# A change to a kernel

A Trainium2 kernel in raw Bass. Each change is traced through the code before it is run; then its result is given, and at the end why.

## The inputs

From the reference program:

~~~python
kernel_name = 'mk_vit_tower_d1_tok_img512_r4_383f45'
~~~

The reference program's inputs, by name, type and shape:

~~~text
x: float32 [128, 3, 224, 224]
L0_tok_W: float32 [128, 2352]
L0_tok_b: float32 [128]
L0_tok_class_token: float32 [1, 128]
L0_tok_pos_embed: float32 [65, 128]
L0_attn_in_proj_w: float32 [128, 128]
L0_attn_conv_v_w: float32 [64, 1, 3]
L0_attn_conv_hs_w: float32 [64, 1, 3]
L0_attn_hs_proj_w: float32 [24, 64]
L0_attn_dt_proj_w: float32 [64, 8]
L0_attn_dt_proj_b: float32 [64]
L0_attn_A_log: float32 [64, 8]
L0_attn_D_param: float32 [64]
L0_attn_out_proj_w: float32 [128, 128]
L0_ffn_w_gating: float32 [128, 6]
L0_ffn_gamma: float32 [128]
L0_ffn_w1: float32 [6, 128, 512]
L0_ffn_w2: float32 [6, 512, 128]
~~~

## The kernel

This version passes the check below. Parts that the changes do not touch are left out, as marked.

~~~python
import concourse.bass as bass
from concourse import mybir
from concourse.alu_op_type import AluOpType as ALU
from contextlib import ExitStack
F32 = mybir.dt.float32
I32 = mybir.dt.int32
ACT = mybir.ActivationFunctionType
AX = mybir.AxisListType
ds = bass.ds
B, C, IMG = 128, 3, 224
NP, PATCH = 8, 28
K = C * PATCH * PATCH
D = 128
L = NP * NP + 1
G = 2
GB = B // G
HB = GB // 2
NS = 8
CH = D // 2
E = 6
# ... lines 21 to 23 left out
NC = (L - 1) // CL
# ... lines 25 to 28 left out
TT = 4
NT = 1 + NC * TT
NX = 40
LW = L * HB
XW = LW // 5
SD = 2
NSC = 32 // SD
SEQ = SD * NS
# ... lines 37 to 41 left out
RW = D + 2
NO_TOKEN = 1 << 20
T_TM, T_CM, T_IN = 5, 12, 17
NSP = 3
NU = 10
def tower(nc, x_main, x_rem, w_main, w_rem, tok_b, cls, pos, w_in, cw_v, cw_h, w_hs, w_dt, b_dt,
          a_log, d_par, w_out, w_gate, gamma, w1, w2, consts, out):
    ctx = ExitStack()
    with ctx:
        def sb(name, shape, dt=F32):
            return ctx.enter_context(nc.sbuf_tensor(name, shape, dt))
        def sem(name):
            return ctx.enter_context(nc.semaphore(name))
# ... lines 55 to 62 left out
        lhs_xd = sb("lhs_xd", [128, 128])
        lhs_dt = sb("lhs_dt", [128, 128])
        wo = sb("wo", [128, 4, D])
        wg = sb("wg", [128, E])
        atab = sb("atab", [128, 32 * NS])
        hT = sb("hT", [128, G * NC, TT, RW])
        hC = sb("hC", [128, G, RW])
        stage_a = sb("stage", [128, 2, CW])
        xn_a = sb("xn", [128, 2, TT, D])
        h2s_a = sb("h2s", [128, 2, TT, D])
        xnT_a = sb("xnT", [128, 2, CW])
# ... lines 74 to 76 left out
        stage, xn, h2s, xnT, bst, mv, ln = ([t[:, q] for q in range(2)] for t in (stage_a, xn_a, h2s_a, xnT_a, bst_a, mv_a, ln_a))
# ... lines 78 to 80 left out
        vh = sb("vh", [128, 2, L + 2, HB])
        vz = sb("vz", [128, LW])
        uz = sb("uz", [128, LW])
        deltaT = sb("deltaT", [128, LW])
        duT = sb("duT", [128, LW])
        xdT = sb("xdT", [128, LW])
        yT = sb("yT", [128, LW])
        tA = sb("tA", [128, 2, SEQ * L])
        tB = sb("tB", [128, 2, SEQ * L])
# ... lines 90 to 93 left out
        rt = sb("rt", [128, 6, NT * E])
# ... lines 95 to 100 left out
        ps = [ctx.enter_context(nc.psum_tensor(f"ps{i}", [128, 512], F32)) for i in range(8)]
# ... lines 102 to 104 left out
        psG = ps[7]
        xsd = nc.dram_tensor("expert_scratch", [G * NX * 128, RW], F32).ap()
        flat_ring = ring[:, :, :].rearrange("p a b -> p (a b)")
        w1_sb = flat_ring[:, 0:E * H]
        w2_sb = flat_ring[:, E * H:2 * E * H]
        o = 2 * E * H
        assert o + NU * (RW + D) <= SLOTS * SK * CW
        xs_sb = flat_ring[:, o:o + NU * RW].rearrange("p (a b) -> p a b", a=NU)
        ys_sb = flat_ring[:, o + NU * RW:o + NU * (RW + D)].rearrange("p (a b) -> p a b", a=NU)
        hid = [hid_a[:, 0, :], hid_a[:, 1, :]]
        hidT = [hidT_a[:, 0, :], hidT_a[:, 1, :]]
# ... lines 116 to 121 stand in the diff
        bcol, clscol, b2col, dcol, gcol, onecol, clsp = (col[:, i:i + 1] for i in (0, 1, 2, 3, 4, 5, 6))
        cwv, cwh = col[:, 8:11], col[:, 11:14]
        s_const = sem("s_const")
# ... lines 125 to 139 left out
        s_rstd = sem("s_rstd")
        s_xn = sem("s_xn")
        s_cm = sem("s_cm")
        s_xnT = sem("s_xnT")
        s_vh = sem("s_vh")
        s_vh_out = sem("s_vh_out")
        s_conv = sem("s_conv")
        s_silu = sem("s_silu")
        s_pm = sem("s_pm")
        s_pm_out = sem("s_pm_out")
# ... lines 150 to 155 stand in the diff
        s_op = sem("s_op")
        s_op_out = sem("s_op_out")
        s_h2 = sem("s_h2")
        s_h2_st = [sem(f"s_h2_st{i}") for i in range(2)]
        s_lg = sem("s_lg")
        s_lg_out = sem("s_lg_out")
        s_xnn = sem("s_xnn")
        s_mask = sem("s_mask")
        s_dl = sem("s_dl")
        s_ex = sem("s_ex")
# ... lines 166 to 168 left out
        s_xs = [sem(f"s_xs{i}") for i in range(NU // 2)]
# ... lines 170 to 177 left out
        s_add = [sem(f"s_add{i}") for i in range(NU // 2)]
        NCONST = 16 * 13
        block = ctx.enter_context(nc.Block())
        def over_chunks(eng, body, group_start):
            for g in range(G):
                group_start(g)
                body(NC * g, 0, g, 0)
                body(NC * g + 1, 1, g, 1)
# ... lines 186 to 191 stand in the diff
        def _(sp):
            n = 0
            def load(dst, src):
                sp.dma_start(dst, src).then_inc(s_const, 16)
            def constants():
# ... lines 197 to 201 left out
                for half in range(2):
# ... lines 203 to 207 left out
            def chunk(c, h, g, first):
                for s in range(SLOTS):
                    if not (g == 0 and first == 0):
                        sp.wait_ge(s_ring_used, (SLOTS + 1) * (c - 1) + s + 1)
                    sp.dma_start(ring[:, s, :], x_main[ds(c, 1), s, :, :].rearrange("o p f -> (o p) f")).then_inc(s_slot[s], 16)
# ... lines 213 to 216 left out
                sp.dma_start(ring_rem[:, h, :], x_rem[ds(c, 1), :, :].rearrange("o p f -> (o p) f")).then_inc(s_rem[h], 16)
            over_chunks(sp, chunk, lambda g: None)
            sp.wait_ge(s_ring_used, (SLOTS + 1) * G * NC)
            sp.dma_start(w1_sb.rearrange("p (e h) -> p e h", e=E), w1).then_inc(s_ew, 16)
            sp.dma_start(w2_sb.rearrange("p (e c d) -> p (e c) d", e=E, c=H // 128), w2).then_inc(s_ew, 16)
            for g in range(G):
                og = out[g * GB:(g + 1) * GB, 1:L, :].rearrange("b (j t r) d -> j r b t d", t=TT, r=2)
                for j in range(9):
                    m = 9 * g + j
                    sp.wait_ge(s_h2, m + 1)
                    if j == 0:
                        sp.dma_start(out[g * GB:(g + 1) * GB, 0, :], h2s[m % 2][0:GB, 0, :]).then_inc(s_h2_st[m % 2], 32)
                    else:
                        for r in range(2):
                            sp.dma_start(og[j - 1, r], h2s[m % 2][GB * r:GB * r + GB, :, :]).then_inc(s_h2_st[m % 2], 16)
                xs_v = xsd[g * NX * 128:(g + 1) * NX * 128, :].rearrange("(n t p) d -> n p t d", t=2, p=128)
                sp.wait_ge(s_scat, 16 * NT * (g + 1))
                for q in range(NU // 2):
                    if g > 0:
                        sp.wait_ge(s_add[q], 32 * (NX // NU) * g)
                    sp.dma_start(xs_sb[:, 2 * q:2 * q + 2, :], xs_v[q]).then_inc(s_xs[q], 16)
                with sp.Fori(1, NX // NU) as i:
                    for q in range(NU // 2):
                        sp.wait_ge(s_add[q], i * 32 + 32 * (NX // NU) * g)
                        sp.dma_start(xs_sb[:, 2 * q:2 * q + 2, :],
                                     xs_v[ds(i * (NU // 2) + q, 1)].rearrange("o p t d -> (o p) t d")).then_inc(s_xs[q], 16)
            for q in range(NU // 2):
                sp.wait_ge(s_add[q], 32 * (NX // NU) * G)
        @block.tensor
        def _(pe):
# ... lines 247 to 265 left out
            def to_channels(widths, q):
                for t, w in enumerate(widths):
                    m = pe.transpose(psB[:, t * 128:t * 128 + w], xn[q][0:w, t, :], ident[0:w, 0:w])
                m.then_inc(s_cm, 1)
            def in_proj(n, width):
                pe.wait_ge(s_xnT, n + 1)
                if not (type(n) is int and n == 0):
                    pe.wait_ge(s_vh_out, n)
# ... lines 274 to 280 left out
            def unit_1(n, c):
                pe.wait_ge(s_tok_out, c + 1)
                pe.wait_ge(s_xn, n)
                to_tokens(stage[0], [128] * TT)
            def unit_2(n):
                pe.wait_ge(s_xn, n + 1)
                pe.wait_ge(s_xnT, n)
                to_channels([128] * TT, 0)
            def scan_projection(g, i):
                k = 10 * g + i
                if k >= 2:
# ... lines 292 to 298 stand in the diff
                if g > 0 or first >= 2:
                    pe.wait_ge(s_tok_out, c - 1)
                for t in range(KT):
                    if t == T_TM:
                        if g == 0 and first == 0:
                            pe.wait_ge(s_const, NCONST)
                            pe.wait_ge(s_init, 3)
                            to_tokens(hC[:, 0, :], [128])
# ... lines 307 to 327 left out
            pe.wait_ge(s_silu, 1)
            chunk(NC + 2, 0, 1, 2, {**{1 + k: k for k in range(5)}, **{7 + k: 5 + k for k in range(5)}})
            chunk(NC + 3, 1, 1, 3)
            with pe.Fori(NC // 2 + 2, NC) as i:
# ... lines 332 to 336 left out
            def out_step(g, i):
                m = 9 * g + i
                if i < 9:
                    nl, off = (1, 0) if i == 0 else (CL, (1 + CL * (i - 1)) * HB)
                    if m >= 2:
# ... lines 342 to 371 stand in the diff
                    if k % 2 == 0:
                        pe.wait_ge(s_xs[k // 2], (s - k) // NU * 16 + 16 * (NX // NU * g + 1) if type(s) is int
                                   else experts["pass"] * 16 + 16 * (NX // NU * g + 1))
                    if not (type(a) is int and a < 2):
                        pe.wait_ge(s_xp_out, a - 1)
                    pe.transpose(ps[k % 2][:, 0:128], xs_sb[:, k, 0:D], ident).then_inc(s_xp, 1)
                if do[1]:
                    b, q = a - 1, (k + 1) % 2
                    e = pe.value_load(texp[0:1, g, ds(s - 1, 1)], min_val=0, max_val=(E - 1) * H)
                    experts[(k - 1) % NU] = e
                    pe.wait_ge(s_xp_out, b + 1)
                    if not (type(b) is int and b < 2):
                        pe.wait_ge(s_hid, b - 1)
                    pe.matmul(ps[2 + q][:, :], xeT[q], w1_sb[:, ds(e, H)], start=True, stop=True).then_inc(s_up, 1)
                if do[2]:
                    b, q = a - 2, k % 2
                    pe.wait_ge(s_hid, b + 1)
                    if not (type(b) is int and b < 2):
                        pe.wait_ge(s_ht_out, b - 1)
                    for c in range(4):
                        mm = pe.transpose(ps[4 + q][:, c * 128:c * 128 + 128], hid[q][:, c * 128:c * 128 + 128], ident)
                    mm.then_inc(s_ht, 1)
                if do[3]:
                    b, q = a - 3, (k + 1) % 2
                    e = experts.get((k - 3) % NU)
                    if e is None:
                        e = pe.value_load(texp[0:1, g, ds(s - 3, 1)], min_val=0, max_val=(E - 1) * H)
                    pe.wait_ge(s_ht_out, b + 1)
                    if not (type(b) is int and b < 2):
                        pe.wait_ge(s_dn_out, b - 1)
                    for c in range(4):
                        mm = pe.matmul(ps[6 + q][:, 0:D], hidT[q][:, c * 128:c * 128 + 128],
                                       w2_sb[:, ds(e + c * D, D)], start=(c == 0), stop=(c == 3))
                    mm.then_inc(s_dn, 1)
            for g in range(G):
# ... lines 407 to 424 stand in the diff
                with pe.Fori(1, NX // NU) as i:
                    ex = {"pass": i}
                    for k in range(NU):
                        expert_step(g, i * NU + k, k, (1, 1, 1, 1), ex)
                ex = {}
                for k in range(3):
                    expert_step(g, NX + k, k, (0, k < 1, k < 2, 1), ex)
        @block.scalar
        def _(act):
            def ld(dst, src):
                act.dma_start(dst, src).then_inc(s_const_a, 16)
# ... lines 436 to 452 left out
            nc.scalar.drain()
            nc.scalar.mul(atab[:, :], atab[:, :], -1.0)
            nc.scalar.mul(b2col, b2col, 2.0).then_inc(s_init_a, 1)
            def norm(n, widths, src, q=0):
                act.wait_ge(s_rstd, n + 1)
                for t, w in enumerate(widths):
                    i = nc.scalar.activation(xn[q][0:w, t, :], src[0:w, t * D:(t + 1) * D], ACT.Identity,
                                             bias=ln[q][0:w, 3, t:t + 1], scale=ln[q][0:w, 2, t:t + 1])
                i.then_inc(s_xn, 1)
            def copy_cm(n, w, q=0):
                act.wait_ge(s_cm, n + 1)
                nc.scalar.activation(xnT[q][:, 0:w], psB[:, 0:w], ACT.Copy).then_inc(s_xnT, 1)
            def unit(n, dst, w):
                act.wait_ge(s_vh, n + 1)
                nc.scalar.activation(dst, psV[:, :].rearrange("p (k f) -> p k f", k=2)[:, :, 0:w], ACT.Copy).then_inc(s_vh_out, 1)
# ... lines 468 to 470 left out
            nc.scalar.drain()
# ... lines 472 to 474 left out
            def unit_of(c, g, first):
                if first == 0:
                    pos0 = (2 + CL * (NC - 1)) * HB
                else:
                    if first == 1 and g == 1:
                        act.wait_ge(s_conv, 1)
# ... lines 481 to 483 left out
            def chunk(c, h, g, first):
                if not (g == 0 and first == 0):
                    norm(c, [128] * TT, psA)
                    copy_cm(c, CW)
                    unit_of(c, g, first)
                copy_hT(c)
            def copy_hT(c):
                act.wait_ge(s_tok_out, c + 1)
                nc.scalar.activation(hT[:, ds(c, 1), :, 0:D].rearrange("p o t f -> p (o t) f"),
                                     stage[0].rearrange("p (t f) -> p t f", t=TT), ACT.Copy).then_inc(s_hT, 1)
            zf = tA[:, :, :].rearrange("p a b -> p (a b)")
# ... lines 495 to 504 stand in the diff
                        nc.scalar.activation(yT[:, sl], psM[(10 * g + i) % 2][:, 0:XW], ACT.Copy).then_inc(s_pm_out, 1)
# ... lines 506 to 521 stand in the diff
                zv = xsd.bitcast(I32).rearrange("(p r) d -> p (r d)", p=128)
                FW = G * NX * RW
                for o1 in range(0, FW, 1024):
                    w = min(1024, FW - o1)
                    act.dma_start(zv[:, o1:o1 + w], fill[:, 0:w]).then_inc(s_zero, 16)
            nc.scalar.drain()
# ... lines 528 to 530 left out
            with act.Fori(1, NC // 2) as i:
                chunk(i * 2, 0, 0, 2)
                chunk(i * 2 + 1, 1, 0, 2)
            fill_scratch()
            chunk(NC, 0, 1, 0)
            chunk(NC + 1, 1, 1, 1)
# ... lines 537 to 545 stand in the diff
            copy_hT(c)
            chunk(NC + 3, 1, 1, 3)
            decay(0, 0)
            decay(1, 1)
            with act.Fori(NC // 2 + 2, NC) as i:
                for k in range(2):
                    c, ks = i * 2 + k, i * (2 * NSP) + (NSP * k + 2 - (NC // 2 + 2) * 2 * NSP)
                    norm(c, [128] * TT, psA)
                    copy_cm(c, CW)
                    decay(ks, (NSP * k) % 2)
                    unit_of(c, 1, 4)
                    decay(ks + 1, (NSP * k + 1) % 2)
                    copy_hT(c)
                    decay(ks + 2, (NSP * k) % 2)
            norm(16, [128] * TT, psA)
            copy_cm(16, CW)
            unit(16, vhf[:, :, (2 + CL * (NC - 1)) * HB:(2 + CL * NC) * HB], CL * HB)
            for ks in range(4 * NSP + 2, NSC):
# ... lines 564 to 583 stand in the diff
                    act.wait_ge(s_xp, a + 1)
                    nc.scalar.activation(xeT[k % 2], ps[k % 2][:, 0:128], ACT.Copy, scale=gcol).then_inc(s_xp_out, 1)
                if do[1]:
                    q = (k + 1) % 2
                    act.wait_ge(s_up, a)
                    nc.scalar.activation(hid[q], ps[2 + q][:, :], ACT.Gelu).then_inc(s_hid, 1)
                if ht and do[2]:
# ... lines 591 to 618 stand in the diff
        def _(dve):
            def dr():
                nc.vector.drain()
            nc.vector.memset(lhs_xd[:, :], 0.0)
            nc.vector.memset(lhs_dt[:, :], 0.0)
# ... lines 624 to 626 left out
            dr()
# ... lines 628 to 633 left out
            nc.vector.tensor_tensor(clsp, clscol, posT[:, 0:1], ALU.mult).then_inc(s_init, 1)
            dr()
            nc.vector.tensor_copy(hC[:, :, 0:128], col[:, 6:7].rearrange("p (o f) -> p o f", o=1).broadcast_to([128, G, 128])).then_inc(s_init, 1)
            def stats(n, widths, src, q=0):
                for t, w in enumerate(widths):
                    nc.vector.bn_stats(bst[q][0:w, t, :], src[0:w, t * D:(t + 1) * D])
                dr()
                for t, w in enumerate(widths):
                    i = nc.vector.bn_aggr(mv[q][0:w, t, :], bst[q][0:w, t, :])
                i.then_inc(s_stat, 1)
            def unit_stats(c):
                dve.wait_ge(s_tm, c + 1)
                stats(c, [128] * TT, psA)
            def chunk(c, h, g, first):
                if not (g == 0 and first == 0):
                    unit_stats(c)
                evacuate(c, h, g)
            def evacuate(c, h, g):
# ... lines 652 to 654 left out
                pv = posT[:, ds(c * CL + (1 - g * NC * CL), CL)].rearrange("p (l o) -> p l o", o=1).broadcast_to([128, CL, GB])
                nc.vector.scalar_tensor_tensor(
# ... lines 657 to 677 stand in the diff
            def scan_prep(g):
                dve.wait_ge(s_sp, g + 1)
                nc.vector.tensor_scalar(duT[:, :], ef, 1.0, -1.0, ALU.add, ALU.add)
                dr()
                nc.vector.tensor_tensor(duT[:, :], ef, duT[:, :], ALU.subtract)
                dr()
                nc.vector.tensor_tensor(duT[:, :], duT[:, :], deltaT[:, :], ALU.add)
                dr()
# ... lines 686 to 720 stand in the diff
            chunk(0, 0, 0, 0)
            chunk(1, 1, 0, 1)
            with dve.Fori(1, NC // 2) as i:
                chunk(i * 2, 0, 0, 2)
# ... lines 725 to 731 stand in the diff
            prep_xd(0)
            evacuate(NC + 2, 0, 1)
# ... lines 734 to 736 left out
            with dve.Fori(NC // 2 + 2, NC) as i:
                for k in range(2):
                    unit_stats(i * 2 + k)
                    for j in range(NSP * k, NSP * k + NSP):
                        o1 = j - (NC // 2 + 2) * 2 * NSP
                        scan(i * (2 * NSP) + o1, j % 2, i * (2 * NSP * SD) + o1 * SD)
                    evacuate(i * 2 + k, k, 1)
            dve.wait_ge(s_tm, 17)
            stats(16, [128] * TT, psA)
            for ks in range(4 * NSP, NSC):
                scan(ks, ks % 2, ks * SD)
# ... lines 748 to 753 stand in the diff
                    if m >= 2:
                        dve.wait_ge(s_tm, m + 16)
                    if i == 0:
                        nc.vector.tensor_tensor(stage[m % 2][:, 0:w], psT[m % 2][:, 0:w], hC[:, g, 0:w], ALU.add).then_inc(s_op_out, 1)
                    else:
# ... lines 759 to 780 stand in the diff
            def over_e(ap):
                return ap.rearrange("p (t o) -> p t o", o=1).broadcast_to([128, NT, E])
            def route(g):
                e8 = cst[:, C_E8:C_E8 + E]
                e8b = e8.rearrange("p (o e) -> p o e", o=1).broadcast_to([128, NT, E])
                dr()
                nc.vector.tensor_reduce(r1[:, 0, :], lg[:, :, :], AX.X, ALU.max)
                dr()
                nc.vector.tensor_tensor(v3(1), lg[:, :, :], over_e(r1[:, 0, :]), ALU.is_ge)
                nc.vector.tensor_tensor(v3(2), lg[:, :, :], over_e(r1[:, 0, :]), ALU.subtract).then_inc(s_dl, 1)
# ... lines 791 to 797 left out
                nc.vector.memset(rt[GB:128, 0, 0:E], 0.0).then_inc(s_mask, 1)
                dve.wait_ge(s_ex, g + 1)
# ... lines 800 to 855 left out
                dr()
                nc.vector.tensor_scalar(slot[:, g, :], r1[:, 7, :], float(g * NX * 128), None, ALU.add).then_inc(s_route, 1)
            def expert_step(g, s, k, do, ht):
                a = s + g * NX
                if ht and do[0]:
                    dve.wait_ge(s_ht, a - 1)
                    nc.vector.tensor_copy(hidT[k % 2], ps[4 + k % 2][:, :]).then_inc(s_ht_out, 1)
                if do[1]:
                    j = (k - 3) % NU
                    dve.wait_ge(s_dn, a - 2)
# ... lines 866 to 890 stand in the diff
                    scan_end(1)
        @block.gpsimd
        def _(pool):
            def norm(n, nt, second, q=0):
                pool.wait_ge(s_stat, n + 1)
                v = slice(0, nt)
                ln, mv = ln_a[:, q], mv_a[:, q]
                nc.gpsimd.tensor_tensor(ln[:, 0, v], mv[:, v, 1], epsT[:, v], ALU.add)
                nc.gpsimd.tensor_scalar(ln[:, 1, v], mv[:, v, 0], -1.0, None, ALU.mult)
                nc.gpsimd.drain()
                nc.gpsimd.tensor_tensor(ln[:, 2, v], ln[:, 0, v], mhalf[:, v], ALU.pow)
                nc.gpsimd.drain()
                i = nc.gpsimd.tensor_tensor(ln[:, 3, v], ln[:, 1, v], ln[:, 2, v], ALU.mult)
                if second:
                    nc.gpsimd.tensor_tensor(ln[:, 4, v], ln[:, 2, v], ln[:, 2, v], ALU.mult)
                    nc.gpsimd.drain()
                    nc.gpsimd.tensor_tensor(ln[:, 4, v], ln[:, 4, v], mv[:, v, 1], ALU.mult)
                    nc.gpsimd.drain()
                    nc.gpsimd.tensor_scalar(ln[:, 4, v], ln[:, 4, v], EPS, None, ALU.add)
                    nc.gpsimd.drain()
                    i = nc.gpsimd.tensor_tensor(ln[:, 5, v], ln[:, 4, v], mhalf[:, v], ALU.pow)
                i.then_inc(s_rstd, 1)
            dv = deltaT[:, :].rearrange("p (l d) -> p d l", d=32)
# ... lines 914 to 920 stand in the diff
                    r = nc.gpsimd.tensor_tensor(t4[:, i, :, 1:L], d1, a1, ALU.mult)
                r.then_inc(s_expo, 1)
            last_token = nc.gpsimd.to_reg(B * L - 1)
            pool.wait_ge(s_init, 1)
            norm(0, 1, False)
            norm(1, TT, False)
            with pool.Fori(2, NC) as n:
                norm(n, TT, False)
            for n in range(NC, NC + 4):
                norm(n, TT, False)
# ... lines 931 to 943 left out
            for g in range(G):
# ... lines 945 to 949 left out
                for t in range(NT):
                    src = hC[0:GB, g, :] if t == 0 else hT[:, NC * g + (t - 1) // TT, (t - 1) % TT, :]
                    idx = slot[0:GB, g, 0:1] if t == 0 else slot[:, g, t:t + 1]
                    nc.gpsimd.indirect_dma_start(out=xsd, out_offset=bass.IndirectOffsetOnAxis(ap=idx, axis=0),
                                                 in_=src, in_offset=None).then_inc(s_scat, 16)
                for q in range(2):
                    pool.wait_ge(s_h2_st[q], 32 * ((9 * (g + 1) - q + 1) // 2))
                def add(a, k):
                    pool.wait_ge(s_dn_out, a + 1)
                    nc.gpsimd.nop(nofuse=True)
                    nc.gpsimd.indirect_dma_start(out=out.rearrange("b l d -> (b l) d"),
# ... lines 961 to 982 stand in the diff
    import concourse.bacc as bacc
    from concourse.bass_utils import run_bass_kernel_spmd as run
# ... lines 985 to 987 left out
    x = a["x"].reshape(G, GB, C, NP, PATCH, NP, PATCH).transpose(2, 4, 6, 0, 3, 5, 1).reshape(K, B * (L - 1))
# ... lines 989 to 1021 left out
~~~

## The check

Each version is built for the chip and then run in the instruction-level simulator with its race detector on. The run must end, and the outputs must be finite and agree with the reference within bounds. A version can fail by a data race, a semaphore race, a deadlock, NaN or inf, wrong values, a read of memory that it has not written, or a refusal by the build. The simulator fills memory that was never written with NaN and refuses most reads of bytes that still belong to an earlier tile.

## Change 1, to the kernel above

~~~diff
--- before.py
+++ after.py
@@ -116,6 +116,12 @@
         xeT = [xeT_a[:, 0, :], xeT_a[:, 1, :]]
         fill = yT[:, 0:1024].bitcast(I32)
         NZ = -(-G * NX * RW // 1024)
+        vz_g = [vz[:, :], vh[:, 0, 1:L + 1, :].rearrange("p l b -> p (l b)")]
+        uz_g = [uz[:, :], vh[:, 1, 1:L + 1, :].rearrange("p l b -> p (l b)")]
+        tA_b = [tA[:, 0, :], tA[:, 1, :], vz[:, 0:SEQ * L]]
+        tB_b = [tB[:, 0, :], tB[:, 1, :], vz[:, SEQ * L:2 * SEQ * L]]
+        N_OUT = 14
+        NPRE = NSC - NSP * (NX // NU)
         ident = cst[:, C_ID:C_ID + 128]
         ones_sq = cst[:, C_ONE:C_ONE + 128]
         tri = cst[:, C_TRI:C_TRI + 128]
@@ -150,6 +156,7 @@
         s_sp = sem("s_sp")
         s_du = sem("s_du")
         s_expo = sem("s_expo")
+        s_expo_d = sem("s_expo_d")
         s_decay = sem("s_decay")
         s_scan = sem("s_scan")
         s_y = sem("s_y")
@@ -186,6 +193,9 @@
                 with eng.Fori(1, NC // 2) as i:
                     body(i * 2 + NC * g, 0, g, 2)
                     body(i * 2 + (NC * g + 1), 1, g, 2)
+        PROJ_AT = {9: (0, 1), 10: (2, 3), 11: (4,), 12: (5, 6, 7), 13: (8, 9)}
+        def scan_parts(k):
+            return [divmod(n, 4) for n in range(4 * NSP) if n * NU // (4 * NSP) == k]
         def widths_of(j):
             return [GB] if j == 0 else [128] * TT
         @block.sync
@@ -292,7 +302,7 @@
                     pe.wait_ge(s_pm_out, k - 1)
                 if i == 5:
                     pe.wait_ge(s_pm_out, k)
-                src, lhs = (uz, lhs_xd) if i < 5 else (yT, lhs_dt)
+                src, lhs = (uz_g[g], lhs_xd) if i < 5 else (yT, lhs_dt)
                 pe.matmul(psM[k % 2][:, 0:XW], lhs[:, :], src[:, (i % 5) * XW:(i % 5 + 1) * XW],
                           start=True, stop=True).then_inc(s_pm, 1)
             def chunk(c, h, g, first, between={}):
@@ -342,30 +352,30 @@
                         pe.wait_ge(s_op_out, m - 1)
                     dst = psT[m % 2][:, 0:nl * GB].rearrange("p (l b) -> p l b", b=GB)
                     for half in range(2):
-                        for k, src in enumerate((vz, uz)):
+                        for k, src in enumerate((vz_g[g], uz_g[g])):
                             mm = pe.matmul(dst[:, :, HB * half:HB * half + HB], wo[:, 2 * half + k, :],
                                            src[:, off:off + nl * HB], start=(k == 0), stop=(k == 1))
                     mm.then_inc(s_op, 1)
-                if i >= 3:
-                    u = m - 3
-                    pe.wait_ge(s_xnT, u + 18)
-                    if u >= 1:
-                        pe.wait_ge(s_lg_out, u)
-                    for t, wd in enumerate(widths_of(i - 3)):
-                        mm = pe.matmul(psG[0:wd, t * 8:t * 8 + E], xnT[u % 2][:, t * 128:t * 128 + wd], wg[:, :],
-                                       start=True, stop=True)
-                    mm.then_inc(s_lg, 1)
                 if 1 <= i < 10:
                     u = m - 1
                     pe.wait_ge(s_op_out, u + 1)
                     if u >= 1:
                         pe.wait_ge(s_h2, u)
                     to_tokens(stage[u % 2], widths_of(i - 1))
-                if 2 <= i < 11:
-                    u = m - 2
+                if 3 <= i < 12:
+                    u = m - 3
                     pe.wait_ge(s_xn, u + 18)
                     pe.wait_ge(s_xnT, u + 17)
-                    to_channels(widths_of(i - 2), u % 2)
+                    to_channels(widths_of(i - 3), u % 2)
+                if 4 <= i < 13:
+                    u = m - 4
+                    pe.wait_ge(s_xnT, u + 18)
+                    if u >= 1:
+                        pe.wait_ge(s_lg_out, u)
+                    for t, wd in enumerate(widths_of(i - 4)):
+                        mm = pe.matmul(psG[0:wd, t * 8:t * 8 + E], xnT[u % 2][:, t * 128:t * 128 + wd], wg[:, :],
+                                       start=True, stop=True)
+                    mm.then_inc(s_lg, 1)
             def expert_step(g, s, k, do, experts):
                 a = s + g * NX
                 if do[0]:
@@ -407,18 +417,19 @@
                 if g == 1:
                     pe.wait_ge(s_dn_out, NX)
                 pe.wait_ge(s_y, g + 1)
-                for i in range(12):
+                for i in range(N_OUT):
                     out_step(g, i)
+                    if g == 0:
+                        if i == 9:
+                            pe.wait_ge(s_silu, 2)
+                        for k in PROJ_AT.get(i, ()):
+                            scan_projection(1, k)
+                pe.wait_ge(s_pm_out, 20)
                 pe.wait_ge(s_mask, g + 1)
                 pe.matmul(psM[0][:, 0:NT * E], tri, rt[:, 0, :], start=True, stop=True)
                 pe.matmul(psM[1][:, 0:NT * E], ones_sq, rt[:, 0, :], start=True, stop=True).then_inc(s_rank, 1)
                 pe.wait_ge(s_ew, 32)
                 pe.wait_ge(s_route, g + 1)
-                if g == 0:
-                    pe.wait_ge(s_silu, 2)
-                    for i in range(10):
-                        scan_projection(1, i)
-                    pe.wait_ge(s_pm_out, 20)
                 ex = {}
                 for s in range(NU):
                     expert_step(g, s, s, (1, s >= 1, s >= 2, s >= 3), ex)
@@ -495,10 +506,10 @@
             ef = tB[:, :, :].rearrange("p a b -> p (a b)")
             def silus(g):
                 act.wait_ge(s_conv, g + 1)
-                nc.scalar.activation(vz[:, :], vz[:, :], ACT.Silu)
-                nc.scalar.activation(uz[:, :], uz[:, :], ACT.Silu).then_inc(s_silu, 1)
-            def projections(g, i0):
-                for i in range(i0, i0 + 5):
+                nc.scalar.activation(vz_g[g], (vz[:, :], zf)[g], ACT.Silu)
+                nc.scalar.activation(uz_g[g], (uz[:, :], ef)[g], ACT.Silu).then_inc(s_silu, 1)
+            def projections(g, which):
+                for i in which:
                     act.wait_ge(s_pm, 10 * g + i + 1)
                     sl = slice((i % 5) * XW, (i % 5 + 1) * XW)
                     if i < 5:
@@ -506,16 +517,21 @@
                     else:
                         nc.scalar.activation(zf[:, sl], psM[(10 * g + i) % 2][:, 0:XW], ACT.Identity,
                                              bias=b2col).then_inc(s_pm_out, 1)
-            def softplus(g):
+            def softplus(g, between=lambda: None):
                 nc.scalar.drain()
                 nc.scalar.activation(ef, zf, ACT.Abs)
+                between()
                 nc.scalar.drain()
                 nc.scalar.activation(ef, ef, ACT.Exp, scale=-1.0)
                 nc.scalar.drain()
                 nc.scalar.activation(deltaT[:, :], ef, ACT.Ln, bias=onecol).then_inc(s_sp, 1)
             def decay(ks, q):
                 act.wait_ge(s_expo, ks + 1)
-                v = tA[:, q, :].rearrange("p (s l) -> p s l", l=L)[:, :, 1:L]
+                v = tA_b[q].rearrange("p (s l) -> p s l", l=L)[:, :, 1:L]
+                nc.scalar.activation(v, v, ACT.Exp).then_inc(s_decay, 1)
+            def decay_beside(i, j):
+                act.wait_ge(s_expo, i * NSP + (NSC + j + 1))
+                v = tA_b[j].rearrange("p (s l) -> p s l", l=L)[:, :, 1:L]
                 nc.scalar.activation(v, v, ACT.Exp).then_inc(s_decay, 1)
             def fill_scratch():
                 act.wait_ge(s_zero_set, 1)
@@ -537,9 +553,9 @@
             silus(0)
             act.wait_ge(s_zero, 16 * NZ)
             c = NC + 2
-            projections(0, 0)
+            projections(0, range(5))
             norm(c, [128] * TT, psA)
-            projections(0, 5)
+            projections(0, range(5, 10))
             copy_cm(c, CW)
             softplus(0)
             unit_of(c, 1, 2)
@@ -564,20 +580,23 @@
                 decay(ks, ks % 2)
             def out_step(g, i):
                 m = 9 * g + i
+                if 3 <= i < 12:
+                    u, widths = m - 3, widths_of(i - 3)
+                    if u >= 2:
+                        act.wait_ge(s_xnn, u - 1)
+                    norm(u + 17, widths, h2s[u % 2].rearrange("p t d -> p (t d)"), u % 2)
+                if 4 <= i < 13:
+                    u = m - 4
+                    copy_cm(u + 17, sum(widths_of(i - 4)), u % 2)
                 if 1 <= i < 10:
                     u, widths = m - 1, widths_of(i - 1)
                     act.wait_ge(s_tm, u + 18)
                     if u >= 2:
                         act.wait_ge(s_h2_st[u % 2], 32 * (u // 2))
+                        nc.scalar.drain()
                     nc.scalar.activation(h2s[u % 2][0:widths[0], 0:len(widths), :],
                                          psA[0:widths[0], 0:len(widths) * D].rearrange("p (t d) -> p t d", d=D),
                                          ACT.Copy).then_inc(s_h2, 1)
-                if 2 <= i < 11:
-                    u, widths = m - 2, widths_of(i - 2)
-                    if u >= 2:
-                        act.wait_ge(s_xnn, u - 1)
-                    norm(u + 17, widths, h2s[u % 2].rearrange("p t d -> p (t d)"), u % 2)
-                    copy_cm(u + 17, sum(widths), u % 2)
             def expert_step(g, s, k, do, ht):
                 a = s + g * NX
                 if do[0]:
@@ -591,28 +610,38 @@
                     act.wait_ge(s_ht, a - 1)
                     nc.scalar.activation(hidT[k % 2], ps[4 + k % 2][:, :], ACT.Copy).then_inc(s_ht_out, 1)
             for g in range(G):
-                for i in range(12):
+                def route_exp():
+                    act.wait_ge(s_dl, g + 1)
+                    nc.scalar.activation(rt[:, 2, :], rt[:, 2, :], ACT.Exp).then_inc(s_ex, 1)
+                for i in range(N_OUT):
                     out_step(g, i)
-                act.wait_ge(s_dl, g + 1)
-                nc.scalar.activation(rt[:, 2, :], rt[:, 2, :], ACT.Exp).then_inc(s_ex, 1)
+                    if g == 0:
+                        if i == 6:
+                            silus(1)
+                        if i == 9:
+                            act.wait_ge(s_y, 1)
+                        projections(1, PROJ_AT.get(i, ()))
                 if g == 0:
-                    silus(1)
-                    act.wait_ge(s_y, 1)
-                    projections(1, 0)
-                    projections(1, 5)
-                    softplus(1)
-                def half(g, s0, k0, flags):
-                    for k in range(k0, k0 + NU // 2):
-                        expert_step(g, s0 + (k - k0), k, flags(k), g == 0)
-                decays = (lambda ks: (decay(ks, 0), decay(ks + 1, 1))) if g == 0 else (lambda ks: None)
-                first = lambda k: (1, k >= 1, k >= 2)
-                for h in range(2):
-                    decays(NSC + 2 * h)
-                    half(g, h * (NU // 2), h * (NU // 2), first)
-                with act.Fori(1, NX // NU) as i:
-                    for h in range(2):
-                        decays(i * 4 + (NSC + 2 * h))
-                        half(g, i * NU + h * (NU // 2), h * (NU // 2), lambda k: (1, 1, 1))
+                    softplus(1, route_exp)
+                    for n in range(NPRE):
+                        act.wait_ge(s_expo_d, n + 1)
+                        v = tA_b[(n - NPRE) % 3].rearrange("p (s l) -> p s l", l=L)[:, :, 1:L]
+                        nc.scalar.activation(v, v, ACT.Exp).then_inc(s_decay, 1)
+                    decay_beside(0, 0)
+                    decay_beside(0, 1)
+                else:
+                    route_exp()
+                def expert_pass(i, flags, last=False):
+                    for k in range(NU):
+                        expert_step(g, i * NU + k, k, flags(k), g == 0)
+                        if g == 0 and k == 1:
+                            decay_beside(i, 2)
+                        if g == 0 and k in (4, 8) and not last:
+                            decay_beside(i + 1, (4, 8).index(k))
+                expert_pass(0, lambda k: (1, k >= 1, k >= 2))
+                with act.Fori(1, NX // NU - 1) as i:
+                    expert_pass(i, lambda k: (1, 1, 1))
+                expert_pass(NX // NU - 1, lambda k: (1, 1, 1), last=True)
                 for k in range(2):
                     expert_step(g, NX + k, k, (0, k < 1, 1), g == 0)
         @block.vector
@@ -657,21 +686,23 @@
                     out=stage[0].rearrange("p (l b) -> p l b", b=GB),
                     in0=psT[h][:, :].rearrange("p (l b) -> p l b", b=GB), scalar=bcol, in1=pv,
                     op0=ALU.add, op1=ALU.mult).then_inc(s_tok_out, 1)
-            def conv(g):
-                dve.wait_ge(s_vh_out, NC * g + NC + 1)
-                for tap in range(3):
-                    for kind, (dst, w) in enumerate(((vz, cwv), (uz, cwh))):
-                        src = vh[:, kind, tap:tap + L, :].rearrange("p l b -> p (l b)")
-                        if tap == 0:
-                            i = nc.vector.tensor_scalar(dst[:, :], src, w[:, 0:1], None, ALU.mult)
-                        else:
-                            i = nc.vector.scalar_tensor_tensor(out=dst[:, :], in0=src, scalar=w[:, tap:tap + 1],
-                                                               in1=dst[:, :], op0=ALU.mult, op1=ALU.add)
-                    if tap < 2:
-                        dr()
-                i.then_inc(s_conv, 1)
             zf = tA[:, :, :].rearrange("p a b -> p (a b)")
             ef = tB[:, :, :].rearrange("p a b -> p (a b)")
+            def conv_part(g, n):
+                tap, kind = divmod(n, 2)
+                dst, w = ((vz, uz), (zf, ef))[g][kind][:, :], (cwv, cwh)[kind]
+                src = vh[:, kind, tap:tap + L, :].rearrange("p l b -> p (l b)")
+                if n == 0:
+                    dve.wait_ge(s_vh_out, NC * g + NC + 1)
+                if tap == 0:
+                    i = nc.vector.tensor_scalar(dst, src, w[:, 0:1], None, ALU.mult)
+                else:
+                    if kind == 0:
+                        dr()
+                    i = nc.vector.scalar_tensor_tensor(out=dst, in0=src, scalar=w[:, tap:tap + 1],
+                                                       in1=dst, op0=ALU.mult, op1=ALU.add)
+                if n == 5:
+                    i.then_inc(s_conv, 1)
             def prep_xd(g):
                 dve.wait_ge(s_pm_out, 10 * g + 5)
                 nc.vector.transpose(xdT[:, :], yT[:, :])
@@ -686,35 +717,51 @@
                 nc.vector.scalar_tensor_tensor(out=zf, in0=zf, scalar=0.0, in1=duT[:, :], op0=ALU.max, op1=ALU.add)
                 dr()
                 nc.vector.transpose(deltaT[:, :], zf)
-                nc.vector.tensor_tensor(ef, zf, uz[:, :], ALU.mult)
+                nc.vector.tensor_tensor(ef, zf, uz_g[g], ALU.mult)
                 dr()
                 i = nc.vector.memset(tA[:, :, :].rearrange("p a (s l) -> p (a s) l", l=L)[:, :, 0:1], 0.0)
                 if g == 0:
                     i.then_inc(s_scan, 2)
+                else:
+                    nc.vector.memset(tA_b[2].rearrange("p (s l) -> p s l", l=L)[:, :, 0:1], 0.0)
                 nc.vector.transpose(duT[:, :], ef).then_inc(s_du, 1)
                 dr()
             duv = duT[:, :].rearrange("p (l d) -> p d l", d=32)
             xdv = xdT[:, :].rearrange("p (l r) -> p r l", r=32)
             yv = yT[:, :].rearrange("p (l d) -> p d l", d=32)
-            def scan(ks, q, d0):
-                t4 = tB[:, q, :].rearrange("p (d n l) -> p d n l", d=SD, n=NS)
+            def scan_part(n, ks, q, d0):
+                t4 = tB_b[q].rearrange("p (d n l) -> p d n l", d=SD, n=NS)
                 du4 = duv[:, ds(d0, SD), :].rearrange("p d (o l) -> p d o l", o=1).broadcast_to([128, SD, NS, L])
                 b4 = xdv[:, 8:16, :].rearrange("p (o n) l -> p o n l", o=1).broadcast_to([128, SD, NS, L])
                 c4 = xdv[:, 16:24, :].rearrange("p (o n) l -> p o n l", o=1).broadcast_to([128, SD, NS, L])
-                nc.vector.tensor_tensor(t4, du4, b4, ALU.mult)
-                dr()
-                dve.wait_ge(s_decay, ks + 1)
-                nc.vector.tensor_tensor_scan(tB[:, q, :], tA[:, q, :], tB[:, q, :], 0.0, ALU.mult, ALU.add).then_inc(s_scan, 1)
-                dr()
-                nc.vector.tensor_tensor(t4, t4, c4, ALU.mult)
-                dr()
-                nc.vector.tensor_reduce(yv[:, ds(d0, SD), :], tB[:, q, :].rearrange("p (d n l) -> p d l n", d=SD, n=NS),
-                                        AX.X, ALU.add)
+                if n == 0:
+                    nc.vector.tensor_tensor(t4, du4, b4, ALU.mult)
+                    return
+                dr()
+                if n == 1:
+                    dve.wait_ge(s_decay, ks + 1)
+                    nc.vector.tensor_tensor_scan(tB_b[q], tA_b[q], tB_b[q], 0.0, ALU.mult, ALU.add).then_inc(s_scan, 1)
+                if n == 2:
+                    nc.vector.tensor_tensor(t4, t4, c4, ALU.mult)
+                if n == 3:
+                    nc.vector.tensor_reduce(yv[:, ds(d0, SD), :], tB_b[q].rearrange("p (d n l) -> p d l n", d=SD, n=NS),
+                                            AX.X, ALU.add)
+            def scan(ks, q, d0):
+                for n in range(4):
+                    scan_part(n, ks, q, d0)
+            def expo(n):
+                t4 = tA_b[(n - NPRE) % 3].rearrange("p (d n l) -> p d n l", d=SD, n=NS)
+                for i in range(SD):
+                    d1 = deltaT[:, :].rearrange("p (l d) -> p d l", d=32)[:, SD * n + i:SD * n + i + 1, 1:L].broadcast_to([128, NS, L - 1])
+                    a1 = atab[:, :].rearrange("p (d n) -> p d n", n=NS)[:, SD * n + i:SD * n + i + 1, :].rearrange(
+                        "p o n -> p n o").broadcast_to([128, NS, L - 1])
+                    r = nc.vector.tensor_tensor(t4[:, i, :, 1:L], d1, a1, ALU.mult)
+                r.then_inc(s_expo_d, 1)
             def scan_end(g):
                 dr()
                 nc.vector.transpose(zf, yT[:, :])
                 dr()
-                nc.vector.scalar_tensor_tensor(out=uz[:, :], in0=uz[:, :], scalar=dcol, in1=zf,
+                nc.vector.scalar_tensor_tensor(out=uz_g[g], in0=uz_g[g], scalar=dcol, in1=zf,
                                                op0=ALU.mult, op1=ALU.add).then_inc(s_y, 1)
             dve.wait_ge(s_tm, 1)
             stats(0, [128], psA)
@@ -725,7 +772,8 @@
                 chunk(i * 2 + 1, 1, 0, 2)
             chunk(NC, 0, 1, 0)
             unit_stats(NC + 1)
-            conv(0)
+            for n in range(6):
+                conv_part(0, n)
             evacuate(NC + 1, 1, 1)
             unit_stats(NC + 2)
             dve.wait_ge(s_init_a, 1)
@@ -748,6 +796,10 @@
             scan_end(0)
             def out_step(g, i):
                 m = 9 * g + i
+                if 2 <= i < 11:
+                    u = m - 2
+                    dve.wait_ge(s_h2, u + 1)
+                    stats(u + 17, widths_of(i - 2), h2s[u % 2].rearrange("p t d -> p (t d)"), u % 2)
                 if i < 9:
                     w = sum(widths_of(i))
                     dve.wait_ge(s_op, m + 1)
@@ -759,22 +811,18 @@
                         nc.vector.tensor_tensor(stage[m % 2].rearrange("p (t f) -> p t f", t=TT),
                                                 psT[m % 2][:, :].rearrange("p (t f) -> p t f", t=TT),
                                                 hT[:, NC * g + i - 1, :, 0:D], ALU.add).then_inc(s_op_out, 1)
-                if 1 <= i < 10:
-                    u = m - 1
-                    dve.wait_ge(s_h2, u + 1)
-                    stats(u + 17, widths_of(i - 1), h2s[u % 2].rearrange("p t d -> p (t d)"), u % 2)
-                if 2 <= i < 11:
-                    u = m - 2
+                if 3 <= i < 12:
+                    u = m - 3
                     dve.wait_ge(s_xn, u + 18)
-                    for t, wd in enumerate(widths_of(i - 2)):
-                        dst = hC[0:wd, g, 0:D] if i == 2 else hT[:, NC * g + i - 3, t, 0:D]
+                    for t, wd in enumerate(widths_of(i - 3)):
+                        dst = hC[0:wd, g, 0:D] if i == 3 else hT[:, NC * g + i - 4, t, 0:D]
                         r = nc.vector.tensor_scalar(dst, xn[u % 2][0:wd, t, :], ln[u % 2][0:wd, 5, t:t + 1], None, ALU.mult)
                     r.then_inc(s_xnn, 1)
-                if i >= 3:
-                    u, wd = m - 3, widths_of(i - 3)
+                if 5 <= i < 14:
+                    u, wd = m - 5, widths_of(i - 5)
                     dve.wait_ge(s_lg, u + 1)
                     src = psG[0:wd[0], 0:8 * len(wd)].rearrange("p (t e) -> p t e", e=8)[:, :, 0:E]
-                    t0 = 0 if i == 3 else 1 + TT * (i - 4)
+                    t0 = 0 if i == 5 else 1 + TT * (i - 6)
                     nc.vector.tensor_copy(lg[0:wd[0], t0:t0 + len(wd), :], src).then_inc(s_lg_out, 1)
             def v3(i):
                 return rt[:, i, :].rearrange("p (t e) -> p t e", e=E)
@@ -866,25 +914,30 @@
                     nc.vector.tensor_scalar(ys_sb[:, j, :], ps[6 + (k + 1) % 2][:, 0:D], xs_sb[:, j, D:D + 1], None,
                                             ALU.mult).then_inc(s_dn_out, 1)
             for g in range(G):
-                for i in range(12):
+                for i in range(N_OUT):
                     out_step(g, i)
+                    if g == 0 and i < 6:
+                        conv_part(1, i)
+                    if g == 0 and i == 12:
+                        prep_xd(1)
                 route(g)
                 if g == 0:
-                    conv(1)
-                    prep_xd(1)
                     scan_prep(1)
-                scans = (lambda i, h: [scan(i * 4 + (NSC + 2 * h + q), q, i * (4 * SD) + (2 * h + q) * SD) for q in range(2)]
-                         ) if g == 0 else (lambda i, h: None)
-                def half(s0, k0, flags):
-                    for k in range(k0, k0 + NU // 2):
-                        expert_step(g, s0 + (k - k0), k, flags(k), g == 1)
-                for h in range(2):
-                    scans(0, h)
-                    half(h * (NU // 2), h * (NU // 2), lambda k: (k >= 2, k >= 3))
+                    for n in range(3):
+                        expo(n)
+                    for n in range(NPRE):
+                        scan(NSC + n, (n - NPRE) % 3, n * SD)
+                        if n + 3 < NPRE:
+                            expo(n + 3)
+                def expert_pass(i, flags):
+                    for k in range(NU):
+                        expert_step(g, i * NU + k, k, flags(k), g == 1)
+                        if g == 0:
+                            for j, n in scan_parts(k):
+                                scan_part(n, i * NSP + (NSC + NPRE + j), j, i * (NSP * SD) + (NPRE + j) * SD)
+                expert_pass(0, lambda k: (k >= 2, k >= 3))
                 with dve.Fori(1, NX // NU) as i:
-                    for h in range(2):
-                        scans(i, h)
-                        half(i * NU + h * (NU // 2), h * (NU // 2), lambda k: (1, 1))
+                    expert_pass(i, lambda k: (1, 1))
                 for k in range(3):
                     expert_step(g, NX + k, k, (k < 2, 1), g == 1)
                 if g == 0:
@@ -914,7 +967,9 @@
             av = atab[:, :].rearrange("p (d n) -> p d n", n=NS)
             def expo(ks, q, d0):
                 pool.wait_ge(s_scan, ks + 1)
-                t4 = tA[:, q, :].rearrange("p (d n l) -> p d n l", d=SD, n=NS)
+                expo_into(tA_b[q], d0)
+            def expo_into(buf, d0):
+                t4 = buf.rearrange("p (d n l) -> p d n l", d=SD, n=NS)
                 for i in range(SD):
                     d1 = dv[:, ds(d0 + i, 1), 1:L].broadcast_to([128, NS, L - 1])
                     a1 = av[:, ds(d0 + i, 1), :].rearrange("p o n -> p n o").broadcast_to([128, NS, L - 1])
@@ -961,22 +1016,25 @@
                                                  out_offset=bass.IndirectOffsetOnAxis(ap=xs_sb[:, k, D + 1:D + 2].bitcast(I32), axis=0),
                                                  in_=ys_sb[:, k, :], in_offset=None, bounds_check=last_token,
                                                  oob_is_err=False, compute_op=ALU.add).then_inc(s_add[k // 2], 16)
+                def expo_beside(i, j):
+                    pool.wait_ge(s_scan, i * NSP + (NSC + NPRE + j))
+                    expo_into(tA_b[j], i * (NSP * SD) + (NPRE + j) * SD)
                 if g == 0:
                     pool.wait_ge(s_du, 2)
-                def expos(i, h):
-                    if g == 0:
-                        for q in range(2):
-                            expo(i * 4 + (NSC + 2 * h + q), q, i * (4 * SD) + (2 * h + q) * SD)
-                expos(0, 0)
-                expos(0, 1)
-                for a in range(2):
-                    add(g * NX + a, a)
-                with pool.Fori(1, NX // NU) as i:
-                    for h in range(2):
-                        expos(i, h)
-                        for k in range(5 * h - 8, 5 * h - 3):
-                            add(i * NU + (g * NX + k), k % NU)
-                for a in range(NX - 8, NX):
+                    for j in range(NSP):
+                        expo_beside(0, j)
+                LAG = 5
+                def expert_pass(i, first=False, last=False):
+                    for k in range(NU):
+                        if not (first and k < LAG):
+                            add(i * NU + (g * NX + k - LAG), (k - LAG) % NU)
+                        if g == 0 and k in (1, 5, 8) and not last:
+                            expo_beside(i + 1, (1, 5, 8).index(k))
+                expert_pass(0, first=True)
+                with pool.Fori(1, NX // NU - 1) as i:
+                    expert_pass(i)
+                expert_pass(NX // NU - 1, last=True)
+                for a in range(NX - LAG, NX):
                     add(g * NX + a, a % NU)
 def kernel(**inputs):
     import numpy as np
~~~

### Trace

1. Hunks in order.
- Setup: `vz_g`, `uz_g` put group 1's gates in the interior of `vh`; `tA_b[2]`, `tB_b[2]` are the two halves of `vz`; NPRE = 16 - 3*4 = 4, N_OUT = 14. One new semaphore, `s_expo_d`. `PROJ_AT`, `scan_parts`.
- PE: the projection source is `uz_g[g]`; out_step moves to_channels to lag 3 and logits to lag 4; group 1's projections move into steps 9 to 13.
- ACT: `silus(1)` reads tA/tB and writes `vh`; `softplus` takes `route_exp`; norm at lag 3, copy_cm at lag 4; decays interleave with expert steps.
- DVE: conv and scan split into parts; stats at lag 2, xnn at lag 3, lg_out at lag 5; a DVE `expo`; three scan buffers.
- Pool: `expo_beside`, LAG = 5.

2. Sizes. L = 65, HB = 32, LW = 2080, SEQ*L = 1040, so `vz[:, SEQ*L:2*SEQ*L]` ends at 2080 exactly. `vh[:, 0, 1:L+1, :]` flattens to 2080 contiguous elements, matching zf. All start at partition 0 and no SBUF is added.

3. PE/ACT/DVE pipeline, middle step m. PE out-projection waits for s_op_out m-1 (DVE step m-1). PE to_tokens(m-1) needs h2(m-2), from ACT step m-1. PE to_channels(m-3) needs norm(m-3), first in ACT step m, and copy_cm(m-4), next in ACT step m, whose s_cm came from PE step m-1. Logits(m-4) need that copy and lg_out(m-5), in DVE step m. DVE step m needs s_lg for m-5 (PE m-1), h2(m-2) (ACT m-1) and norm(m-3) (ACT m). ACT norm(m-3) needs stats(m-3), DVE step m-1. No cycle.

4. Do the double buffers survive the new lags?
- `h2s`: ACT norm(m-3) reads the half that h2(m-1) then overwrites. The added `nc.scalar.drain()` and the `s_h2_st` wait stand between; DVE's stats read is behind s_rstd. Closed.
- `xn`: norm(u) follows copy_cm(u-2), one step earlier on ACT, so PE has read xn of u-2; `act.wait_ge(s_xnn, u - 1)` covers DVE.
- `ln`, `mv`: stats(u) is in DVE step u+2, after xnn(u-2) in step u+1, which waited for s_xn. Pool's norm(u) needs stats(u), so ln of u-2 is free and mv has been read.
- `xnT`: copy_cm(u) waits for s_cm of u, issued after logits(u-2). The Trainium skill states that matmuls complete in program order. Closed.
- `stage`: `dve.wait_ge(s_tm, m + 16)` is the transpose of m-2.

5. End indices. xnn at i = 3 goes to hC, at i = 4 to hT[NC*g], at 11 to hT[NC*g+7]. lg at i = 5 has t0 = 0, at 6 t0 = 1, at 13 t0 = 29, covering 29 to 32 of NT = 33. Right, and logits of u = 8 are issued at PE i = 12.

6. Group 1's convolution. DVE parts 0 to 5 follow out steps 0 to 5 and write tA/tB. The last use, scan_end(0) reading zf, is older, with the s_op wait (PE behind s_y) in between; Pool's expos were consumed through s_decay. `vh` is complete by s_vh_out 17. Taps keep `dr()` before each read of dst. `silus(1)` at ACT i = 6 waits for s_conv 2, given at DVE i = 5, which needs only ACT steps up to 5. It overwrites vh only after all taps have read it.

7. Projections. PE i = 9: k = 10 and 11 wait for s_pm_out 9 and 10, already given. i = 10 (items 2, 3) waits for 11 and 12; i = 11 (item 4) waits for 13; i = 12 item 5 waits for 15, given by ACT at i = 11. ACT takes the same items at the same i, after its out_step. yT is overwritten only after `act.wait_ge(s_y, 1)`. DVE prep_xd(1) at i = 12 waits for 15, and lg_out(7), which PE's i = 12 logits need, comes before it. Does psM reach the rank matmuls while ACT still reads it? `pe.wait_ge(s_pm_out, 20)` closes that. The assignment of psM is left out; psG is ps[7], and nothing printed shows an overlap with psT, psA or psB.

8. `route_exp` inside softplus: ACT waits for s_dl 1 after Abs. DVE reaches it without s_sp, because scan_prep(1) is after route(0). The rank matmuls need s_pm_out 20, reached before softplus. No cycle.

9. vz as scan buffers. Could PE still read group 0's vz? DVE waited for s_op 9 before route, ahead of the memset of `tA_b[2]` and the first expo. After that group 1 uses vh. Column 0 of all three tA buffers is memset; expos and exps touch only 1:L. Every scan entry is therefore written. uz_g[1] is used in scan_prep, scan_end and PE alike.

10. Prelude scans. Buffers (n-4)%3 are 2, 0, 1, 2. DVE fills n = 0, 1, 2, runs scan 0, then expo(3) rewrites buffer 2 after scan 0's drains. ACT waits for s_expo_d 1 to 4 and raises s_decay to 17 to 20; scans wait for 17 to 20. Each of these semaphores has a single incrementing engine.

11. Pool counts. s_scan after group 0 is 2+16 = 18. expo_beside(0,0) waits for 20: scans 0 and 1 done, and scan 1 used buffer 0. (0,1) waits for 21: scan 2, buffer 1. (0,2) waits for 22: scan 3, buffer 2. In general 20+3i+j means scan n-3 done. deltaT is covered by s_du 2. decay_beside waits for s_expo 16+3i+j+1, matching Pool's order; the DVE wait is 3i+20+j+1, matching ACT's order. The last d0 is 18+12 = 30, ending at 32.

12. Interleave deadlock? scan_parts puts the scan of j = 0, 1, 2 at k = 0, 4, 7. Pool in pass i emits expo(i+1,0) at k = 1 (needs DVE step 0), (i+1,1) at k = 5 (DVE step 4), (i+1,2) at k = 8 (DVE step 7); its adds there are at most a = 10i+3, needing DVE step 10i+6. ACT decays (i+1,0) at k = 4, (i+1,1) at k = 8, (i+1,2) at k = 1 of the next pass. Each waits for earlier steps. PE's step 10(i+1) needs adds 10i and 10i+1, at Pool k = 5 and 6, which depend on DVE step 4 only. Last pass: ACT does only (3,2), Pool no expo; totals 4+12 = 16 scans.

13. Adds. Pass 0 does a = 0..4, passes 1, 2 and 3 do 5..34, the tail 35..39, with k = a % 10. s_add and ys_sb reuse keep their order, since xs reload waits for s_add. Expressions such as (i+1)*3+c resemble the existing `(SLOTS + 1) * (c - 1)`.

14. Parts 1 to 3 of each scan begin with `dr()`, and part 0 writes another tB buffer whose old reduce is long past. scan_end(1) drains first. s_y 2 gates PE's group 1 projection out of vh.

15. Nothing found stays open. The riskiest new access is Pool's rewrite of the rotating tA buffers, vz among them; `pool.wait_ge(s_scan, i * NSP + (NSC + NPRE + j))` closes it with the exact count. The remaining doubt is in left-out lines (PSUM names, Pool's norm loop). The version is expected to pass.

Verdict before the run: it passes the check (chance of passing: 84 in 100).

### Result

The version passed the check.

## Why change 1 passed

A near version failed with a data race:

~~~text
RaceCondition: Single-core race (core 0)
WRITE(h2s) without proper synchronization with prior op READ(h2s) which is Activation instruction #188, but this WRITE is only synchronized with Activation instructions through #187.
Prior Instruction I-4265 : ACT Activation wait:S[s_rstd]>=18 out=[dt.float32@xn_set:[[1024, 64], [1, 128]]] in=[dt.float32@h2s_set:[[1024, 64], [1, 128]], dt.float32@ln_set+12:[[48, 64], [1, 1]], dt.float32@ln_set+8:[[48, 64], [1, 1]], 0] func=ActivationFunctionType.Identity  update:S[s_xn]++1
[cut]
~~~

From that version to this one:

~~~diff
--- before.py
+++ after.py
@@ -594,4 +594,5 @@
                     if u >= 2:
                         act.wait_ge(s_h2_st[u % 2], 32 * (u // 2))
+                        nc.scalar.drain()
                     nc.scalar.activation(h2s[u % 2][0:widths[0], 0:len(widths), :],
                                          psA[0:widths[0], 0:len(widths) * D].rearrange("p (t d) -> p t d", d=D),
~~~

The fragile place is ACT's `out_step`. At step m it issues `norm` for m-3, reading `h2s[u % 2]`, and then in the same step writes h2 of m-1 into the same half.

The kernel before change 1 wrote h2 of m-1 one step after `norm` and `copy_cm` of m-3. That `copy_cm` waits for `s_cm`, and PE raises it only after `pe.wait_ge(s_xn, u + 18)`, so the read had finished. Change 1 moves `copy_cm` to lag 4, so this chain now reaches only the norm of m-4. The printed `s_tm` and `s_h2_st` waits do not cover the newest norm either. The added `nc.scalar.drain()` does; the Trainium skill (PSUM page) says a drain waits for the engine to go fully idle.

The near version lacks only that line. Its message names the read as `S[s_rstd]>=18` over 64 partitions, which is `norm(17)` for u = 0 in step 3. The unsynchronised write is then likely h2 of u = 2 in the same step, the first for which `u >= 2` holds. The message says ACT was synchronised only "through #187", while the read is #188.

The rotating scan buffers hold by exact counts: `expo_beside` waits for 20+3i+j, which means the scan three earlier has finished.

The trace in hindsight. The forecast was right. Step 4 decided it: it named the `h2s` half read by the norm of m-3 and the added `nc.scalar.drain()` before the write of m-1. It did not say that moving `copy_cm` removed the old protection through `s_cm`. One detail of step 3 is off by one: PE's out-projection waits for `s_op_out` to reach m-1, which DVE gives in step m-2, not m-1. The later `to_tokens` of m-1 is what needs DVE step m-1, so the conclusion of no cycle stands. Recounted: `s_scan` thresholds 20, 21 and 22 for the first three `expo_beside` calls, scans at k = 0, 4 and 7, adds 5 to 34 in passes 1 to 3, last `d0` 30. The result settles, for the simulator, the doubts in step 7 (assignment of `psM`) and step 15 (Pool's norm loop), which rested on left-out lines. The chip was not run.

To carry over. When a software pipeline's lags change, check for each two-slot buffer whether a wait that ordered an old same-engine read before the next write, such as the one inside `copy_cm`, still covers the newest read; if it does not, a drain or a wait must stand before the write.
